# A change to a kernel

A Trainium2 kernel in Tile for eight cores. Each change is traced through the code before it is run; then its result is given, and at the end why.

## The inputs

From the reference program:

~~~python
kernel_name = 'mk_vit_tower_d1_tok_img2048_r4_ff6c5d'
~~~

The reference program's inputs, by name, type and shape, before any split over the cores:

~~~text
x: bfloat16 [16, 192, 64, 2]
L0_tok_log_dt: bfloat16 [192]
L0_tok_B_ri: bfloat16 [192, 64, 2]
L0_tok_inv_A_real: bfloat16 [192, 64]
L0_tok_A_imag: bfloat16 [192, 64]
L0_attn_Wq: bfloat16 [512, 512]
L0_attn_Wk: bfloat16 [512, 512]
L0_attn_Wv: bfloat16 [512, 1024]
L0_attn_Wg: bfloat16 [512, 1024]
L0_attn_Wo: bfloat16 [1024, 512]
L0_attn_g_norm_weight: bfloat16 [128]
L0_ffn_W_gate: bfloat16 [16, 512]
L0_ffn_W_qkv: bfloat16 [1536, 512]
~~~

## The kernel

This version passes the check below.

~~~python
import numpy as np
import ml_dtypes
import concourse.bass as bass
import concourse.tile as tile
from concourse import mybir
from concourse.libnrt import PhysicalAddress, get_dma_mask_from_physical, logical_to_physical_core_id
F32 = mybir.dt.float32
BF = mybir.dt.bfloat16
ALU = mybir.AluOpType
ACTF = mybir.ActivationFunctionType
AX = mybir.AxisListType
NCORES = 8
TL = 24
T = 192
HID = 512
GROUPS = [list(range(8))]
MAGIC = 12582912.0
TWO_PI = 6.283185
INV_2PI = float(1.0 / (2.0 * np.pi))
LAG = 3
SQA = (1,)
SAFE = 80.0
LJ = (1.0, 0.0, 128.0, 256.0, 384.0)
KSCALE = float(1.0 / np.sqrt(32.0))
def input_shard_spec():
    ax = ("core_a", "core_b", "hbm")
    return {
        "x": (None, ax, None, None),
        "L0_tok_log_dt": (ax,),
        "L0_ffn_W_qkv": (ax, None),
        "L0_tok_B_ri": (ax, None, None),
        "L0_tok_inv_A_real": (ax, None),
        "L0_tok_A_imag": (ax, None),
    }
def _bf(a):
    return np.ascontiguousarray(a.astype(ml_dtypes.bfloat16))
def _consts():
    p = np.arange(128)
    c = {}
    c["ident"] = np.eye(128, dtype=np.float32)
    c["nident"] = -np.eye(128, dtype=np.float32)
    swap = np.zeros((128, 128), np.float32)
    for m in range(128):
        swap[(m // 64) * 64 + ((m % 64) + 32) % 64, m] = 1.0
    c["swap"] = swap
    c["ones512"] = np.full((128, 128), 1.0 / 512, np.float32)
    c["m0"] = (p[None, :] >= p[:, None]).astype(np.float32)
    c["m2"] = c["m0"] * (p[None, :] // 64 == p[:, None] // 64)
    c["ones128"] = np.full((128, 128), 1.0 / 128, np.float32)
    sb = np.zeros((128, 8, 128), np.float32)
    for h in range(8):
        sb[h, h, :] = 1.0
    c["selb"] = sb.reshape(128, 1024)
    c["iota"] = np.tile(np.arange(16, dtype=np.float32)[None], (128, 1))
    names = ["ident", "nident", "ones512", "swap", "m0", "m2", "ones128", "selb", "iota"]
    offs, o = {}, 0
    for n in names:
        offs[n] = (o, c[n].shape[1])
        o += c[n].shape[1]
    cst = _bf(np.concatenate([c[n] for n in names], 1))
    bm = np.zeros((96, 5 * TL + TL * 128), np.float32)
    for g in range(3):
        for t in range(TL):
            for j, l in enumerate(LJ):
                bm[g * 32 + t, j * TL + t] = l
            bm[g * 32 + t, 5 * TL + t * 128:5 * TL + (t + 1) * 128] = np.arange(128)
    bm[24] = 1.0
    bmat = _bf(bm)
    li = np.zeros((128, 5, 64), np.float32)
    li[24, 3] = 0.25
    lhs0 = _bf(li.reshape(128, 320))
    d = np.arange(64)
    inv_freq = 1.0 / 10000.0 ** (np.arange(0, 64, 2) / 64.0)
    t = np.arange(T)
    fr = t[None, :] * inv_freq[d % 32][:, None]
    cos, sin = np.cos(fr), np.sin(fr) * np.where(d < 32, -1.0, 1.0)[:, None]
    rt = np.zeros((128, 4, 4, T), np.float64)
    for h in range(8):
        l2 = np.log2(1.0 - 2.0 ** (-5.0 - h))
        gq = 2.0 ** (l2 * t) / 8.0
        gk = 2.0 ** (-l2 * t)
        r = slice((h % 2) * 64, (h % 2) * 64 + 64)
        rt[r, 0, h // 2] = cos * gq
        rt[r, 1, h // 2] = sin * gq
        rt[r, 2, h // 2] = cos * gk
        rt[r, 3, h // 2] = sin * gk
    rope = _bf(rt.reshape(128, 4 * 4 * T).astype(np.float32))
    return cst, offs, bmat, rope, lhs0
def kernel(tc, ins, outs):
    nc = tc.nc
    out = outs[0]
    V, S, G, PE = nc.vector, nc.scalar, nc.gpsimd, nc.tensor
    cst_np, offs, bmat_np, rope_np, lhs0_np = _consts()
    cst_d = nc.inline_tensor(cst_np, name="k_cst")
    bmat_d = nc.inline_tensor(bmat_np, name="k_bmat")
    rope_d = nc.inline_tensor(rope_np, name="k_rope")
    lhs0_d = nc.inline_tensor(lhs0_np, name="k_lhs0")
    ic_np = np.zeros((128, 2), np.float32)
    ic_np[64:, 0] = 1.0
    ic_np[:64, 1] = 1.0
    ic_d = nc.inline_tensor(ic_np, name="k_ic")
    from contextlib import ExitStack
    with ExitStack() as es:
        cp = es.enter_context(tc.tile_pool(name="cp", bufs=1))
        es2 = ExitStack()
        sp_ = es2.enter_context(tc.tile_pool(name="ssm", bufs=1))
        pools = {"ps": es2.enter_context(tc.tile_pool(name="ps", bufs=8, space=bass.MemoryType.PSUM))}
        def bank(dt=F32):
            return pools["ps"].tile([128, 512 if dt == F32 else 1024], dt, name="bk" if dt == F32 else "bkb", tag="bk")
        def pair():
            return bank()[:, 0:384].rearrange("p (j t) -> p j t", j=2)
        warm = sp_.tile([128, 512], BF, name="warm")
        V.memset(warm[:], 0.0)
        wps = bank()
        for i in range(11):
            PE.matmul(out=wps[:], lhsT=warm[:, 0:128], rhs=warm[:], start=True, stop=True)
        S.preload_act_table_set("natural_log_exp_and_others")
        ldt = sp_.tile([TL, 1], BF, name="ldt")
        nc.sync.dma_start(out=ldt[:], in_=ins["L0_tok_log_dt"][:].rearrange("(t o) -> t o", o=1))
        prm = sp_.tile([TL, 2, 64], BF, name="prm")
        nc.sync.dma_start(out=prm[:, 1, :], in_=ins["L0_tok_inv_A_real"][:, :])
        nc.sync.dma_start(out=prm[:, 0, :], in_=ins["L0_tok_A_imag"][:, :])
        NB = 5 * TL + TL * 128
        bmat = sp_.tile([128, NB], BF, name="bmat")
        V.memset(bmat[96:128, :], 0.0)
        nc.sync.dma_start(out=bmat[0:96, 0:1144], in_=bmat_d[:, 0:1144])
        lhs = sp_.tile([128, 320], BF, name="lhs")
        nc.sync.dma_start(out=lhs[:], in_=lhs0_d[:, :])
        nc.sync.dma_start(out=bmat[0:96, 1144:], in_=bmat_d[:, 1144:])
        cst = cp.tile([128, cst_np.shape[1]], BF, name="cst")
        nc.sync.dma_start(out=cst[:, 0:384], in_=cst_d[:, 0:384])
        bri = sp_.tile([TL, 64, 2], BF, name="bri")
        nc.gpsimd.dma_start(out=bri[:], in_=ins["L0_tok_B_ri"][:, :, :])
        ic = sp_.tile([128, 2], F32, name="ic")
        nc.gpsimd.dma_start(out=ic[:], in_=ic_d[:, :])
        cx = sp_.tile([128, 3, 128], BF, name="cx")
        xf = ins["x"][:, :, :, :].rearrange("c t n r -> (c t) (n r)")
        nc.sync.dma_start(out=cx[:], in_=xf.rearrange("(k p) f -> p k f", p=128))
        eps = cp.tile([128, 1], F32, name="eps")
        G.memset(eps[:], 1e-5)
        def cc(name, rows=128):
            o, n = offs[name]
            return cst[0:rows, o:o + n]
        rope = cp.tile([128, 4, 4, T], BF, name="rope")
        wq = cp.tile([128, 4, 512], BF, name="wq")
        wkk = cp.tile([128, 4, 512], BF, name="wkk")
        wv = cp.tile([128, 4, 1024], BF, name="wv")
        wg = cp.tile([128, 4, 1024], BF, name="wg")
        wo = cp.tile([128, 8, 512], BF, name="wo")
        gt = [cp.tile([128, 8, 512], BF, name=f"gath{i}") for i in range(3)]
        wfT = cp.tile([128, 24, 4, 64], BF, name="wfT")
        wfq = cp.tile([128, 4, 512], BF, name="wfq")
        wsend = cp.tile([128, 832], BF, name="wsend")
        wgT = wsend[:, 768:832].rearrange("p (a c) -> p a c", a=4)
        gnw = cp.tile([128, 1], BF, name="gnw")
        def ld(t, n):
            nc.sync.dma_start(out=t[:], in_=ins[n][:, :].rearrange("(k p) f -> p k f", p=128))
        ld(wq, "L0_attn_Wq")
        ld(wkk, "L0_attn_Wk")
        wf0 = sp_.tile([128, 512], BF, name="wf0")
        nc.sync.dma_start(out=wf0[:], in_=ins["L0_ffn_W_qkv"][0:128, :])
        wf1 = sp_.tile([64, 512], BF, name="wf1")
        nc.sync.dma_start(out=wf1[:], in_=ins["L0_ffn_W_qkv"][128:192, :])
        wgate = sp_.tile([16, 512], BF, name="wgate")
        nc.sync.dma_start(out=wgate[:], in_=ins["L0_ffn_W_gate"][:, :])
        nc.sync.dma_start(out=cst[:, 384:], in_=cst_d[:, 384:])
        nc.sync.dma_start(out=rope[:], in_=rope_d[:, :].rearrange("p (w m t) -> p w m t", w=4, m=4))
        ld(wg, "L0_attn_Wg")
        ld(wv, "L0_attn_Wv")
        nc.sync.dma_start(out=gnw[:], in_=ins["L0_attn_g_norm_weight"][:].rearrange("(p o) -> p o", o=1))
        ident = cc("ident")
        recvn = [cp.tile([128, 8, 4 * TL], BF, name=f"recvn{b}") for b in range(2)]
        recvh = [cp.tile([128, 8, 4 * TL], BF, name=f"recvh{b}") for b in range(2)]
        es4 = ExitStack()
        col0 = es4.enter_context(tc.collective(replica_groups=GROUPS, shared_outs=[x[:] for x in recvn + recvh] + [wfT[:]], sems=5))
        def transpose_w():
            tp = bank(BF)
            o = tp[:, 0:768].rearrange("p (j a c) -> p j a c", j=3, a=4)
            for a in range(4):
                sl = slice(a * 128, (a + 1) * 128)
                PE.transpose(out=o[:, 0:2, a], in_=wf0[:, sl], identity=ident)
                PE.transpose(out=o[:, 2, a], in_=wf1[:, sl], identity=ident[0:64, 0:64])
                PE.transpose(out=tp[:, 768 + a * 16:768 + (a + 1) * 16], in_=wgate[:, sl], identity=ident[0:16, 0:16])
            return tp
        def actset(n):
            S.preload_act_table_set(n)
        dt = sp_.tile([TL, 1], F32, name="dt")
        S.activation(out=dt[:], in_=ldt[:], func=ACTF.Exp)
        ea = sp_.tile([TL, 64], F32, name="ea")
        S.activation(out=ea[:], in_=prm[:, 1, :], func=ACTF.Exp)
        src = sp_.tile([TL, 2, 64], F32, name="src")
        V.tensor_scalar(out=src[:, 0, :], in0=ea[:], scalar1=dt[:], scalar2=-1.0, op0=ALU.mult, op1=ALU.mult)
        u0 = sp_.tile([TL, 64], F32, name="u0")
        V.tensor_scalar(out=u0[:], in0=prm[:, 0, :], scalar1=dt[:], scalar2=INV_2PI, op0=ALU.mult, op1=ALU.mult)
        ur = sp_.tile([TL, 64], F32, name="ur")
        V.tensor_scalar(out=ur[:], in0=u0[:], scalar1=MAGIC, scalar2=-MAGIC, op0=ALU.add, op1=ALU.add)
        V.tensor_tensor(out=src[:, 1, :], in0=u0[:], in1=ur[:], op=ALU.subtract)
        def put(r, s3, eng):
            l5 = lhs[r:r + TL, :].rearrange("p (s n) -> p s n", n=64)
            if eng is V:
                V.tensor_copy(out=l5[:, 2:5], in_=s3[:, 1, :].unsqueeze(1).broadcast_to([TL, 3, 64]))
            else:
                S.activation(out=l5[:, 0:2], in_=s3[:, 0, :].unsqueeze(1).broadcast_to([TL, 2, 64]), func=ACTF.Copy)
        hi = sp_.tile([TL, 2, 64], BF, name="hi")
        V.tensor_copy(out=hi[:], in_=src[:])
        r1 = sp_.tile([TL, 2, 64], F32, name="r1")
        V.tensor_tensor(out=r1[:], in0=src[:], in1=hi[:], op=ALU.subtract)
        mid = sp_.tile([TL, 2, 64], BF, name="mid")
        V.tensor_copy(out=mid[:], in_=r1[:])
        lo = sp_.tile([TL, 2, 64], BF, name="lo")
        V.tensor_tensor(out=lo[:], in0=r1[:], in1=mid[:], op=ALU.subtract)
        for r, t_ in ((0, hi), (32, mid), (64, lo)):
            put(r, t_, S)
            put(r, t_, V)
        lhr, lhu, lhv = lhs[:, 0:128], lhs[:, 128:256], lhs[:, 192:320]
        def gm(a, b_, nm, op=ALU.mult):
            o = sp_.tile([TL, 64], F32, name=nm)
            G.tensor_tensor(out=o[:], in0=a, in1=b_, op=op)
            return o
        Ai, Br, Bi = prm[:, 0, :], bri[:, :, 0], bri[:, :, 1]
        a2s = gm(Ai, Ai, "a2s")
        e2s = gm(ea[:], ea[:], "e2s")
        den = gm(e2s[:], a2s[:], "den", ALU.add)
        rden = sp_.tile([TL, 64], F32, name="rden")
        rcp = V.reciprocal(out=rden[:], in_=den[:])
        x1 = gm(Bi, Ai, "x1")
        x2 = gm(Br, ea[:], "x2")
        n1 = gm(x1[:], x2[:], "n1", ALU.subtract)
        x3 = gm(Br, Ai, "x3")
        x4 = gm(Bi, ea[:], "x4")
        n2 = gm(x3[:], x4[:], "n2", ALU.add)
        nrden = sp_.tile([TL, 64], F32, name="nrden")
        G.tensor_scalar(out=nrden[:], in0=rden[:], scalar1=-1.0, scalar2=1.0, op0=ALU.mult, op1=ALU.mult)
        strip = sp_.tile([TL, 7, 64], F32, name="strip")
        G.tensor_tensor(out=strip[:, 1, :], in0=n1[:], in1=rden[:], op=ALU.mult)
        for blks, n_, rd in (((2, 6), n2, rden), ((0, 4), n2, nrden), ((3, 5), n1, nrden)):
            for k in blks:
                G.tensor_tensor(out=strip[:, k, :], in0=n_[:], in1=rd[:], op=ALU.mult)
        sthi = sp_.tile([TL, 7, 64], BF, name="sthi")
        G.tensor_copy(out=sthi[:], in_=strip[:])
        stlo = sp_.tile([TL, 7, 64], BF, name="stlo")
        G.tensor_tensor(out=stlo[:], in0=strip[:], in1=sthi[:], op=ALU.subtract)
        NS = 5 * TL
        spt = bank()
        for x, lw in enumerate((lhu, lhv)):
            PE.matmul(out=spt[:, x * NS:(x + 1) * NS], lhsT=lw, rhs=bmat[:, 0:NS], start=True, stop=True)
        rsm = sp_.tile([128, 2 * NS], BF, name="rsm")
        V.tensor_scalar(out=rsm[:], in0=spt[:, 0:2 * NS], scalar1=MAGIC, scalar2=-MAGIC, op0=ALU.add, op1=ALU.add)
        for x, lw in enumerate((lhu, lhv)):
            PE.matmul(out=spt[:, x * NS:(x + 1) * NS], lhsT=lw, rhs=bmat[:, 0:NS], start=True, stop=False)
            PE.matmul(out=spt[:, x * NS:(x + 1) * NS], lhsT=cc("nident"), rhs=rsm[:, x * NS:(x + 1) * NS], start=False, stop=True)
        spr = bank()
        PE.matmul(out=spr[:, 0:NS], lhsT=lhr, rhs=bmat[:, 0:NS], start=True, stop=True)
        Ds = sp_.tile([128, NS], F32, name="Ds")
        S.activation(out=Ds[:], in_=spr[:, 0:NS], func=ACTF.Exp)
        NCH, CT = 6, 4
        D = sp_.tile([128, TL * 128], BF, name="D")
        E2 = sp_.tile([128, TL, 128], BF, name="E2")
        vps = []
        lastD = None
        Cs = sp_.tile([128, 2, 16, TL], BF, name="Cs")
        tbl = sp_.tile([128, 2, 4, TL], F32, name="tbl")
        def c_tables():
            cps = bank(BF)[:, 0:768].rearrange("p (w x) -> p w x", w=2)
            for w in range(2):
                for k in range(3):
                    lw = cx[:, k, :].rearrange("p (n r) -> p r n", r=2)[:, w, :]
                    for s2 in range(2):
                        PE.transpose(out=cps[s2 * 64:(s2 + 1) * 64, w, k * 128:(k + 1) * 128], in_=lw, identity=ident)
            return cps
        def c_copy(w):
            o = Cs[:, w, :, :].rearrange("p (b d) t -> p d b t", b=2)
            S.activation(out=o, in_=cps[:, w].rearrange("p (d b t) -> p d b t", d=8, b=2), func=ACTF.Copy)
        def rp_(ch):
            c0 = NS + ch * 512
            rp = bank()
            PE.matmul(out=rp[:], lhsT=lhr, rhs=bmat[:, c0:c0 + 512], start=True, stop=True)
            return S.activation(out=D[:, ch * 512:(ch + 1) * 512], in_=rp[:], func=ACTF.Exp)
        def vp_(ch):
            vp = bank()
            c0 = NS + ch * 512
            PE.matmul(out=vp[:], lhsT=lhu, rhs=bmat[:, c0:c0 + 512], start=True, stop=True)
            rb = sp_.tile([128, 512], BF, name="rb", bufs=3)
            with tc.issue_after(rcp.ins):
                V.tensor_scalar(out=rb[:], in0=vp[:], scalar1=MAGIC, scalar2=-MAGIC, op0=ALU.add, op1=ALU.add)
            vps.append((vp, rb))
        def sub_(ch):
            vp, rb = vps[ch]
            c0 = NS + ch * 512
            PE.matmul(out=vp[:], lhsT=lhu, rhs=bmat[:, c0:c0 + 512], start=True, stop=False)
            PE.matmul(out=vp[:], lhsT=cc("nident"), rhs=rb[:], start=False, stop=True)
        for ch in range(NCH):
            vp_(ch)
            lastD = rp_(ch)
            if ch >= 2:
                sub_(ch - 2)
        sub_(NCH - 2)
        sub_(NCH - 1)
        tp8 = bank()
        for k, st in enumerate((0, 1, 5, 4, 5, 4, 2, 3)):
            for part in (sthi, stlo):
                PE.matmul(out=tp8[:, k * TL:(k + 1) * TL], lhsT=part[:, st:st + 2, :].rearrange("p s n -> p (s n)"), rhs=ident[0:TL, 0:TL], start=(part is sthi), stop=(part is stlo))
        V.tensor_scalar(out=tbl[:].rearrange("p x k t -> p (x k t)"), in0=tp8[:, 0:8 * TL], scalar1=2.0, scalar2=None, op0=ALU.mult)
        cps = c_tables()
        wtp = transpose_w()
        for _ in range(4):
            PE.matmul(out=spr[:], lhsT=warm[:, 0:128], rhs=warm[:], start=True, stop=True)
        with tc.issue_after(lastD.ins):
            actset("silu_and_others")
            ss = sp_.tile([128, 2, 5, TL], F32, name="ss")
            S.activation(out=ss[:].rearrange("p x j t -> p (x j t)"), in_=spt[:, 0:2 * NS], func=ACTF.Sin, scale=TWO_PI)
            X = sp_.tile([128, 2, 5, TL], F32, name="X")
            V.tensor_tensor(out=X[:], in0=ss[:], in1=Ds[:].rearrange("p (j t) -> p j t", j=5).unsqueeze(1).broadcast_to([128, 2, 5, TL]), op=ALU.mult)
            Xp = sp_.tile([128, 2, TL], F32, name="Xp")
            V.tensor_tensor(out=Xp[:], in0=X[:, :, 0, :], in1=ic[:].unsqueeze(2).broadcast_to([128, 2, TL]), op=ALU.subtract)
            pr = sp_.tile([128, 2, 4, TL], F32, name="pr")
            V.tensor_tensor(out=pr[:], in0=tbl[:], in1=Xp[:].unsqueeze(2).broadcast_to([128, 2, 4, TL]), op=ALU.mult)
            cf = sp_.tile([128, 4, TL], F32, name="cf")
            V.tensor_tensor(out=cf[:], in0=pr[:, 0], in1=pr[:, 1], op=ALU.add)
            y1 = sp_.tile([128, 2, 4, TL], F32, name="y1")
            V.tensor_tensor(out=y1[:], in0=X[:, 0, 1:5, :].unsqueeze(1).broadcast_to([128, 2, 4, TL]), in1=cf[:, 0:2].unsqueeze(2).broadcast_to([128, 2, 4, TL]), op=ALU.mult)
            y2 = sp_.tile([128, 2, 4, TL], F32, name="y2")
            V.tensor_tensor(out=y2[:], in0=X[:, 1, 1:5, :].unsqueeze(1).broadcast_to([128, 2, 4, TL]), in1=cf[:, 2:4].unsqueeze(2).broadcast_to([128, 2, 4, TL]), op=ALU.mult)
            YW = sp_.tile([128, 2, 4, TL], BF, name="YW")
            V.tensor_tensor(out=YW[:], in0=y1[:], in1=y2[:], op=ALU.add)
            LCH = 3
            lt = TL // LCH
            tsl = [slice(ch * lt, (ch + 1) * lt) for ch in range(LCH)]
            P12 = [[sp_.tile([128, 4, 16, lt], BF, name=f"P{ch}{w}") for w in range(2)] for ch in range(LCH)]
            def coef(ch):
                for w in range(2):
                    V.tensor_tensor(out=P12[ch][w][:], in0=Cs[:, w, :, tsl[ch]].unsqueeze(1).broadcast_to([128, 4, 16, lt]), in1=YW[:, w, :, tsl[ch]].unsqueeze(2).broadcast_to([128, 4, 16, lt]), op=ALU.mult)
            sns = []
            def sine(ch):
                sn = sp_.tile([128, 512], BF, name="sn", bufs=6)
                sns.append(sn)
                r = S.activation(out=sn[:], in_=vps[ch][0][:], func=ACTF.Sin, scale=TWO_PI)
                for _ in range(1 if ch < 3 else 0):
                    PE.matmul(out=spt[:], lhsT=warm[:, 0:128], rhs=sn[:], start=True, stop=True)
                return r
            def e2_(ch, eng):
                return eng.tensor_tensor(out=E2[:, ch * CT:(ch + 1) * CT, :].rearrange("p t b -> p (t b)"), in0=sns[ch][:], in1=D[:, ch * 512:(ch + 1) * 512], op=ALU.mult)
            sine(0)
            sine(1)
            c_copy(0)
            c_copy(1)
            for ch in range(2, NCH):
                lastS = sine(ch)
            for ch in range(3):
                lastP = e2_(ch, G)
            coef(0)
            e2_(3, V)
            coef(1)
            e2_(4, V)
            e2_(5, V)
            coef(2)
        sh = cp.tile([128, 16, 4, TL], BF, name="sh")
        sn_ = cp.tile([128, 16, 4, TL], BF, name="snrm")
        with tc.issue_after(lastS.ins):
            actset("natural_log_exp_and_others")
            kpss = []
            for ch in range(LCH):
                kps = bank()
                kpss.append(kps)
                for tt in range(lt):
                    for w in range(2):
                        PE.matmul(out=kps[:, tt * 64:(tt + 1) * 64], lhsT=E2[:, ch * lt + tt, :], rhs=P12[ch][w][:, :, :, tt].rearrange("p a c -> p (a c)"), start=(w == 0), stop=(w == 1))
                S.activation(out=sh[:, :, :, tsl[ch]].rearrange("p c a t -> p t a c"), in_=kps[:].rearrange("p (t a c) -> p t a c", t=lt, a=4), func=ACTF.Copy)
            hcs, vss = [], []
            for ch in range(LCH):
                ts = tsl[ch]
                mp = bank()
                for a in range(4):
                    PE.matmul(out=mp[:, 0:128], lhsT=cc("ones512"), rhs=sh[:, :, a, ts], start=(a == 0), stop=(a == 3))
                hc = sp_.tile([128, 16, 4, lt], BF, name="hc", bufs=3)
                V.tensor_tensor(out=hc[:], in0=sh[:, :, :, ts], in1=mp[:, 0:128].rearrange("p (c t) -> p c t", c=16).unsqueeze(2).broadcast_to([128, 16, 4, lt]), op=ALU.subtract)
                hcs.append(hc)
            for ch in range(LCH):
                hc = hcs[ch]
                sq = sp_.tile([128, 16, 4, lt], BF, name="sq", bufs=3)
                if ch in SQA:
                    S.activation(out=sq[:], in_=hc[:], func=ACTF.Square)
                else:
                    V.tensor_tensor(out=sq[:], in0=hc[:], in1=hc[:], op=ALU.mult)
                vp = bank()
                for a in range(4):
                    PE.matmul(out=vp[:, 0:128], lhsT=cc("ones512"), rhs=sq[:, :, a, :], start=(a == 0), stop=(a == 3))
                vss.append(vp)
            for ch in range(LCH):
                lnv = sp_.tile([128, 128], F32, name="lnv", bufs=3)
                S.activation(out=lnv[:], in_=vss[ch][:, 0:128], func=ACTF.Ln, bias=eps[:])
                rstd = sp_.tile([128, 16, lt], BF, name="rstd", bufs=3)
                lastL = S.activation(out=rstd[:].rearrange("p c t -> p (c t)"), in_=lnv[:], func=ACTF.Exp, scale=-0.5)
                V.tensor_tensor(out=sn_[:, :, :, tsl[ch]], in0=hcs[ch][:], in1=rstd[:].unsqueeze(2).broadcast_to([128, 16, 4, lt]), op=ALU.mult)
                for _ in range(2 if ch < 2 else 5):
                    PE.matmul(out=kpss[0][:], lhsT=warm[:, 0:128], rhs=sn_[:, :, :, tsl[ch]].rearrange("p c a t -> p (c a) t"), start=True, stop=True)
        with tc.issue_after(lastL.ins):
            actset("silu_and_others")
            S.activation(out=wsend[:], in_=wtp[:, 0:832], func=ACTF.Copy)
        xs = [(recvn[0], sn_, 0), (recvn[1], sn_, 1), (recvh[0], sh, 0), (recvh[1], sh, 1)]
        for (dst, sr, b), sem in zip(xs, col0.sems):
            col0.remote_dma_broadcast_einops(dst[:], sr[:, b * 8:(b + 1) * 8].rearrange("p d a t -> p d (a t)"), remote_sem=sem, rearrange="R p S f -> S p R f")
        col0.remote_dma_broadcast_einops(wfT[:].rearrange("p (r j) a c -> p r (j a c)", j=3), wsend[:, 0:768], remote_sem=col0.sems[4], repeat="R p f -> S p R f")
        col0.wait_inc(col0.sems[4], 16, acquire=[wfT[:]])
        for (dst, sr, b), sem in zip(xs, col0.sems):
            col0.wait_inc(sem, 16, acquire=[dst[:]])
        es4.close()
        es2.close()
        wks = [es.enter_context(tc.tile_pool(name=f"wk{u}", bufs=1, reuse_waits="tile")) for u in range(3)]
        pss = [es.enter_context(tc.tile_pool(name=f"ps{u}", bufs=(3, 3, 2)[u], space=bass.MemoryType.PSUM, reuse_waits="tile")) for u in range(3)]
        ksz = [cp.tile([128, 4, 128], BF, name=f"ksz{u}") for u in range(3)]
        vsa = [cp.tile([128, 33], BF, name=f"vsa{u}") for u in range(3)]
        p2f = cp.tile([128, 4224], BF, name="p2f")
        p2x = p2f[:].rearrange("p (b x) -> p b x", x=2112)[:, :, 0:2048].rearrange("p b (h z q) -> p h b z q", z=2, q=64)[:, :, :, 0, :]
        p2m = [p2f[:, b * 2048:(b + 1) * 2048].rearrange("p (h q) -> p h q", q=128) for b in range(2)]
        with tc.issue_after(lastP.ins):
            for u in range(3):
                G.memset(ksz[u][:], 0.0)
                G.memset(vsa[u][:, 32:33], 1.0)
            G.memset(p2f[:], 0.0)
            for g in gt:
                G.memset(g[:], 0.0)
        zgs = [cp.tile([128, 8, 128], BF, name=f"zg{u}") for u in range(3)]
        hns = [cp.tile([128, 4, 128], BF, name=f"hn{u}") for u in range(3)]
        hrs = [cp.tile([128, 4, 128], BF, name=f"hr{u}") for u in range(3)]
        def load_h(eng, dst, src, b):
            v = src[b][:].rearrange("p r (a t) -> p a r t", a=4)
            m, t = dst[b], dst[2][:, :, b * 64:(b + 1) * 64]
            eng.tensor_copy(out=m[:, :, 0:120].rearrange("p a (r t) -> p a r t", r=5), in_=v[:, :, 0:5, :])
            eng.tensor_copy(out=m[:, :, 120:128], in_=v[:, :, 5, 0:8])
            eng.tensor_copy(out=t[:, :, 0:16], in_=v[:, :, 5, 8:24])
            return eng.tensor_copy(out=t[:, :, 16:64].rearrange("p a (r t) -> p a r t", r=2), in_=v[:, :, 6:8, :])
        def bk4():
            return bank()[:].rearrange("p (m t) -> p m t", m=4)
        def proj(dst, w, col0, rhs, evac):
            for mq in range(dst.shape[1] // 4):
                pt = bk4()
                for j in range(4):
                    c = col0 + (mq * 4 + j) * 128
                    for a in range(4):
                        PE.matmul(out=pt[:, j], lhsT=w[:, a, c:c + 128], rhs=rhs[:, a, :], start=(a == 0), stop=(a == 3))
                r = evac(dst[:, mq * 4:mq * 4 + 4, :], pt)
            return r
        def acopy(o, i):
            return S.activation(out=o, in_=i, func=ACTF.Copy)
        def gate(u):
            return proj(zgs[u], wg, 0, hns[u], lambda o, i: S.activation(out=o, in_=i, func=ACTF.Silu))
        def rot(u, x, w, m=slice(0, 4)):
            if u < 2:
                return x, rope[:, w, :, 0:128]
            return x.rearrange("p m (b t) -> p m b t", b=2), rope[:, w, :, 128:192].unsqueeze(2).broadcast_to([128, 4, 2, 64])
        def qk(u):
            wk = wks[u]
            roped = []
            for wi, wt in ((0, wq), (2, wkk)):
                qb = wk.tile([128, 4, 128], BF, name="qb", tag="t15", bufs=3)
                r1 = wk.tile([128, 4, 128], BF, name="r1", tag="t15", bufs=3)
                r2 = wk.tile([128, 4, 128], BF, name="r2", tag="t15", bufs=3)
                proj(qb, wt, 0, hns[u], acopy)
                pt = bk4()
                for m in range(4):
                    PE.matmul(out=pt[:, m], lhsT=cc("swap"), rhs=qb[:, m, :], start=True, stop=True)
                x, tb = rot(u, qb[:], wi)
                V.tensor_tensor(out=rot(u, r1[:], wi)[0], in0=x, in1=tb, op=ALU.mult)
                x, tb = rot(u, pt, wi + 1)
                V.tensor_tensor(out=rot(u, r2[:], wi)[0], in0=x, in1=tb, op=ALU.mult)
                ro = cp.tile([128, 4, 128], BF, name=f"ro{wi}_{u}")
                V.tensor_tensor(out=ro[:], in0=r1[:], in1=r2[:], op=ALU.add)
                roped.append(ro)
            return roped
        qks, vss_ = [None] * 3, [None] * 3
        safe = cp.tile([128, 4], BF, name="safe")
        G.memset(safe[:], 1.0)
        safes = cp.tile([128, 8, 4], BF, name="safes")
        again, lasts = [], []
        kas = [cp.tile([128, 1], F32, name=f"ka{u}") for u in range(3)]
        guard = (cp.tile([128, 128], F32, name="kq"), cp.tile([128, 128], F32, name="qk_"), cp.tile([128, 16], F32, name="nm"),
                 cp.tile([128, 4], F32, name="xm"), cp.tile([128, 4, 128], F32, name="sc"), cp.tile([128, 2, 16], BF, name="nh"),
                 cp.tile([8, 2, 2, 128], BF, name="nT"))
        def true_max(u, p0, fq, mask):
            kq, qk_, nm, xm, sc, nh, nT = guard
            BIG = 1.0e30
            V.tensor_scalar(out=kq[:], in0=mask, scalar1=BIG, scalar2=-BIG, op0=ALU.mult, op1=ALU.add)
            tp = bank(BF)
            PE.transpose(out=tp[:, 0:128], in_=mask, identity=ident)
            V.tensor_scalar(out=qk_[:], in0=tp[:, 0:128], scalar1=BIG, scalar2=-BIG, op0=ALU.mult, op1=ALU.add)
            for m in range(4):
                pt = bk4()
                PE.matmul(out=pt, lhsT=fq[:, m, :], rhs=ksz[u][:], start=True, stop=True)
                V.tensor_tensor(out=sc[:], in0=pt, in1=qk_[:].unsqueeze(1).broadcast_to([128, 4, 128]), op=ALU.add)
                V.tensor_reduce(out=nm[:, m * 4:m * 4 + 4], in_=sc[:], axis=AX.X, op=ALU.max)
                if u == 2:
                    pt = bk4()
                    for b in range(2):
                        r = slice(b * 64, b * 64 + 64)
                        PE.matmul(out=pt[r], lhsT=fq[:, m, r], rhs=ksz[b][:], start=True, stop=True)
                    V.tensor_reduce(out=xm[:], in_=pt, axis=AX.X, op=ALU.max)
                    V.tensor_tensor(out=nm[:, m * 4:m * 4 + 4], in0=nm[:, m * 4:m * 4 + 4], in1=xm[:], op=ALU.max)
            V.tensor_scalar(out=nh[:, 0], in0=nm[:], scalar1=-1.0, scalar2=None, op0=ALU.mult)
            V.tensor_tensor(out=nm[:], in0=nm[:], in1=nh[:, 0], op=ALU.add)
            V.tensor_scalar(out=nh[:, 1], in0=nm[:], scalar1=-1.0, scalar2=None, op0=ALU.mult)
            tp = bank(BF)
            for i in range(2):
                for x in range(2):
                    PE.transpose(out=tp[0:8, (i * 2 + x) * 128:(i * 2 + x + 1) * 128], in_=nh[:, i, x * 8:x * 8 + 8], identity=ident)
            V.tensor_copy(out=nT[:].rearrange("p i x q -> p (i x q)"), in_=tp[0:8, 0:512])
            def less_max(o, h, q):
                for i in range(2):
                    PE.matmul(out=o, lhsT=cc("selb", 8)[:, (h % 8) * 128:(h % 8 + 1) * 128], rhs=nT[:, i, h // 8, q], start=False, stop=(i == 1))
            for m in range(4):
                if u == 2:
                    pt = bank()[:].rearrange("p (g b t) -> p g b t", g=4, b=2)
                    for g in range(4):
                        for b in range(2):
                            q = slice(b * 64, b * 64 + 64)
                            PE.matmul(out=pt[:, g, b], lhsT=ksz[b][:, g, :], rhs=fq[:, m, q], start=True, stop=False)
                            less_max(pt[:, g, b], m * 4 + g, q)
                    S.activation(out=p2x[:, m * 4:m * 4 + 4], in_=pt, func=ACTF.Exp)
                pt = bk4()
                for g in range(4):
                    PE.matmul(out=pt[:, g], lhsT=ksz[u][:, g, :], rhs=fq[:, m, :], start=True, stop=False)
                    less_max(pt[:, g], m * 4 + g, slice(0, 128))
                V.tensor_tensor(out=sc[:], in0=pt, in1=kq[:].unsqueeze(1).broadcast_to([128, 4, 128]), op=ALU.add)
                S.activation(out=p0[:, m * 4:m * 4 + 4, :], in_=sc[:], func=ACTF.Exp)
        def unit(u):
            wk, hn, zg = wks[u], hns[u], zgs[u]
            mask = cc("m0" if u < 2 else "m2")
            mask4 = mask.unsqueeze(1).broadcast_to([128, 4, 128])
            qks[u] = qr, kr = qk(u)
            yield
            v = cp.tile([128, 1024], BF, name=f"v{u}")
            vss_[u] = v
            for n in range(2):
                vp = bank()
                for a in range(4):
                    PE.matmul(out=vp[:], lhsT=hn[:, a, :], rhs=wv[:, a, n * 512:(n + 1) * 512], start=(a == 0), stop=(a == 3))
                acopy(v[:, n * 512:(n + 1) * 512], vp[:])
            yield
            s0 = wk.tile([128, 2, 4, 128], BF, name="s0", tag="tA")
            s2 = wk.tile([128, 2, 4, 2, 64], BF, name="s2") if u == 2 else None
            for e in range(2):
                r = slice(e * 64, e * 64 + 64)
                pt = bk4()
                for m in range(4):
                    PE.matmul(out=pt[:, m], lhsT=kr[r, m, :], rhs=qr[r, m, :], start=True, stop=True)
                V.tensor_tensor(out=s0[:, e], in0=pt, in1=mask4, op=ALU.mult)
                if u == 2:
                    pt = bank()[:].rearrange("p (m b t) -> p m b t", m=4, b=2)
                    for m in range(4):
                        for b in range(2):
                            PE.matmul(out=pt[:, m, b], lhsT=qks[b][1][r, m, :], rhs=qr[r, m, b * 64:(b + 1) * 64], start=True, stop=True)
                    acopy(s2[:, e], pt)
            yield
            z = wk.tile([128, 8, 128], BF, name="z")
            osqs = []
            for hh in range(2):
                pt = bk4()
                for j in range(4):
                    h = hh * 4 + j
                    e, m = h % 2, h // 2
                    hs = slice(h * 128, (h + 1) * 128)
                    PE.matmul(out=pt[:, j], lhsT=v[:, hs], rhs=s0[:, e, m, :], start=True, stop=(u < 2))
                    if u == 2:
                        for b in range(2):
                            PE.matmul(out=pt[:, j, b * 64:(b + 1) * 64], lhsT=vss_[b][:, hs], rhs=s2[:, e, m, b, :], start=False, stop=(b == 1))
                osq = wk.tile([128, 4, 128], BF, name=f"osq{hh}")
                S.activation(out=osq[:], in_=pt, func=ACTF.Square)
                V.tensor_tensor(out=z[:, hh * 4:hh * 4 + 4, :], in0=pt, in1=zg[:, hh * 4:hh * 4 + 4, :], op=ALU.mult)
                osqs.append(osq)
            z2 = wk.tile([128, 8, 128], BF, name="z2", tag="tA")
            for hh in range(2):
                ms = bank()
                PE.matmul(out=ms[:], lhsT=cc("ones128"), rhs=osqs[hh][:].rearrange("p j t -> p (j t)"), start=True, stop=True)
                lnm = wk.tile([128, 512], F32, name="lnm", tag="f2")
                S.activation(out=lnm[:], in_=ms[:], func=ACTF.Ln, bias=eps[:])
                rms = wk.tile([128, 512], BF, name=f"rms{hh}")
                S.activation(out=rms[:], in_=lnm[:], func=ACTF.Exp, scale=-0.5)
                V.tensor_tensor(out=z2[:, hh * 4:hh * 4 + 4, :].rearrange("p j t -> p (j t)"), in0=rms[:], in1=z[:, hh * 4:hh * 4 + 4, :].rearrange("p j t -> p (j t)"), op=ALU.mult)
            yield
            yield
            xp = bank()
            for a in range(4):
                PE.matmul(out=xp[:, a * 128:(a + 1) * 128], lhsT=hrs[u][:, a, :], rhs=ident, start=(a == 0), stop=False)
            for h in range(8):
                PE.matmul(out=xp[:], lhsT=z2[:, h, :], rhs=wo[:, h, :], start=False, stop=(h == 7))
            st = wk.tile([128, 6], F32, name="st")
            V.bn_stats(out=st[:], in_=xp[:])
            ag = wk.tile([128, 2], F32, name="ag")
            V.bn_aggr(out=ag[:], in_=st[:])
            lv = wk.tile([128, 1], F32, name="lv")
            S.activation(out=lv[:], in_=ag[:, 1:2], func=ACTF.Ln, bias=eps[:])
            rsd = wk.tile([128, 1], F32, name="rsd")
            S.activation(out=rsd[:], in_=lv[:], func=ACTF.Exp, scale=-0.5)
            xn = wk.tile([128, 512], BF, name="xn", tag="t15", bufs=3)
            V.tensor_scalar(out=xn[:], in0=xp[:], scalar1=ag[:, 0:1], scalar2=rsd[:], op0=ALU.subtract, op1=ALU.mult)
            x2 = wk.tile([128, 512], F32, name="x2")
            acopy(x2[:], xp[:])
            tp = bank(BF)
            for a in range(4):
                PE.transpose(out=tp[:, a * 128:(a + 1) * 128], in_=xn[:, a * 128:(a + 1) * 128], identity=ident)
            xnT = wk.tile([128, 4, 128], BF, name="xnT")
            V.tensor_copy(out=xnT[:].rearrange("p a c -> p (a c)"), in_=tp[:, 0:512])
            yield
            gp = bank()
            for a in range(4):
                PE.matmul(out=gp[:, 0:16], lhsT=xnT[:, a, :], rhs=wgT[:, a, :], start=(a == 0), stop=(a == 3))
            mx = wk.tile([128, 8], F32, name="mx")
            V.max(out=mx[:], in_=gp[:, 0:16])
            mi = wk.tile([128, 8], mybir.dt.uint32, name="mi")
            V.max_index(out=mi[:], in_max=mx[:], in_values=gp[:, 0:16])
            mif = wk.tile([128, 1], F32, name="mif")
            V.tensor_copy(out=mif[:], in_=mi[:, 0:1])
            ind = wk.tile([128, 2, 16], F32, name="ind")
            V.tensor_scalar(out=ind[:, 0], in0=cc("iota"), scalar1=mif[:], scalar2=KSCALE, op0=ALU.is_equal, op1=ALU.mult)
            V.tensor_scalar(out=ind[:, 1], in0=cc("iota"), scalar1=mif[:], scalar2=None, op0=ALU.is_equal)
            nmx = wk.tile([128, 1], F32, name="nmx")
            V.tensor_scalar(out=nmx[:], in0=mx[:, 0:1], scalar1=-1.0, scalar2=None, op0=ALU.mult)
            eg = wk.tile([128, 16], F32, name="eg")
            esum = wk.tile([128, 1], F32, name="esum")
            S.activation(out=eg[:], in_=gp[:, 0:16], func=ACTF.Exp, bias=nmx[:], accum_out=esum[:])
            top = wk.tile([128, 1], F32, name="top")
            V.reciprocal(out=top[:], in_=esum[:])
            yield
            sel = []
            for w in range(2):
                pt = bank()
                for a in range(4):
                    PE.matmul(out=pt[:], lhsT=xnT[:, a, :], rhs=wfT[:, (w + 1) * 8:(w + 2) * 8, a, :], start=(a == 0), stop=(a == 3))
                mk = wk.tile([128, 32, 16], BF, name=f"mk{w}", tag="t15", bufs=3)
                V.tensor_tensor(out=mk[:], in0=pt[:].rearrange("p (h d) -> p d h", h=16), in1=ind[:, w].unsqueeze(1).broadcast_to([128, 32, 16]), op=ALU.mult)
                sl = wk.tile([128, 32], BF, name=f"sel{w}")
                if w == 0:
                    with nc.allow_low_precision("one nonzero term"):
                        V.tensor_reduce(out=sl[:], in_=mk[:], axis=AX.X, op=ALU.add)
                sel.append((mk, sl))
            fq = wk.tile([128, 4, 128], BF, name="fq")
            proj(fq, wfq, 0, xnT, acopy)
            yield
            tp = bank(BF)
            PE.transpose(out=tp[0:32, 0:128], in_=sel[0][1][:], identity=ident)
            for g in range(4):
                r = slice(g * 32, g * 32 + 32)
                if g % 2:
                    acopy(ksz[u][r, g, :], tp[0:32, 0:128])
                else:
                    V.tensor_copy(out=ksz[u][r, g, :], in_=tp[0:32, 0:128])
            with nc.allow_low_precision("one nonzero term"):
                V.tensor_reduce(out=sel[1][1][:], in_=sel[1][0][:], axis=AX.X, op=ALU.add)
            V.tensor_scalar(out=vsa[u][:, 0:32], in0=sel[1][1][:], scalar1=top[:], scalar2=None, op0=ALU.mult)
            qa = wk.tile([128, 1], F32, name="qa")
            V.tensor_reduce(out=qa[:], in_=fq[:], axis=AX.XY, op=ALU.max, apply_absolute_value=True)
            V.tensor_reduce(out=kas[u][:], in_=ksz[u][:], axis=AX.XY, op=ALU.max, apply_absolute_value=True)
            if u == 2:
                for b in range(2):
                    V.tensor_tensor(out=kas[2][:], in0=kas[2][:], in1=kas[b][:], op=ALU.max)
            bp = bank()
            PE.matmul(out=bp[:, 0:1], lhsT=qa[:].broadcast_to([128, 128]), rhs=kas[u][:], start=True, stop=True)
            V.tensor_scalar(out=safe[:, u:u + 1], in0=bp[:, 0:1], scalar1=SAFE, scalar2=None, op0=ALU.is_le)
            if u == 2:
                col = cols[0]
                col.remote_dma_broadcast_einops(safes[:], safe[:], remote_sem=col.sems[4], repeat="R p f -> S p R f")
                col.wait_inc(col.sems[4], 16, acquire=[safes[:]])
            yield
            p0 = wk.tile([128, 16, 128], BF, name="p0")
            for m in range(4):
                if u == 2:
                    pt = bank()[:].rearrange("p (g b t) -> p g b t", g=4, b=2)
                    for g in range(4):
                        for b in range(2):
                            PE.matmul(out=pt[:, g, b], lhsT=ksz[b][:, g, :], rhs=fq[:, m, b * 64:(b + 1) * 64], start=True, stop=True)
                    S.activation(out=p2x[:, m * 4:m * 4 + 4], in_=pt, func=ACTF.Exp)
                pt = bk4()
                for g in range(4):
                    PE.matmul(out=pt[:, g], lhsT=ksz[u][:, g, :], rhs=fq[:, m, :], start=True, stop=True)
                pc = p0[:, m * 4:m * 4 + 4, :]
                S.activation(out=pc, in_=pt, func=ACTF.Exp)
                V.tensor_tensor(out=pc, in0=pc, in1=mask4, op=ALU.mult)
            yield
            again.append((u, p0, fq, x2))
            yield from attend(u, p0, x2, cols[0])
        def to_rank0(col, dst, src, sem):
            for arm in tc.SwitchCoreId([mybir.EngineType.Pool], n=128):
                base = arm.logical - arm.logical % NCORES
                phys = [logical_to_physical_core_id(base + r, arm.node_id_4) for r in range(NCORES)]
                me = arm.logical % NCORES
                to = PhysicalAddress.from_phys(phys[0], node_id=arm.node_id_4)
                masks = [get_dma_mask_from_physical(p, phys[0]) for p in phys]
                col.remote_dma(dst[:, me, :], src, remote_sem=sem, pid=to.pnc, routing_id=to.rid, dma_engine_mask=masks[me])
                if me == 0:
                    col.wait_inc(sem, sum(bin(m).count("1") for m in masks), acquire=[dst])
        od = out[:, :, :].rearrange("(r b) t f -> b t r f", b=2)
        def attend(u, p0, x2, col=None):
            wk = wks[u]
            yn = wk.tile([128, 512], F32, name="yn", tag="f2")
            npc = 2 if u == 2 else 1
            w = 512 // npc
            ots = [wk.tile([128, w], BF, name=f"ot{i}") for i in range(npc)]
            dsts = [gt[u][:].rearrange("p r f -> p (r f)")[:, i * 8 * w:(i + 1) * 8 * w].rearrange("p (r f) -> p r f", r=8) for i in range(npc)]
            for hh in range(2):
                yp = bank()
                for j in range(8):
                    h = hh * 8 + j
                    o = yp[:, j * 33:j * 33 + 33]
                    PE.matmul(out=o, lhsT=p0[:, h, :], rhs=vsa[u][:], start=True, stop=(u < 2))
                    if u == 2:
                        for b in range(2):
                            PE.matmul(out=o, lhsT=p2m[b][:, h, :], rhs=vsa[b][:], start=False, stop=(b == 1))
                yv = yp[:, 0:264].rearrange("p (h d) -> p h d", d=33)
                rc = wk.tile([128, 8, 1], F32, name=f"rc{hh}")
                V.reciprocal(out=rc[:], in_=yv[:, :, 32:33])
                V.tensor_tensor(out=yn[:, hh * 256:(hh + 1) * 256].rearrange("p (h d) -> p h d", d=32), in0=yv[:, :, 0:32], in1=rc[:].broadcast_to([128, 8, 32]), op=ALU.mult)
                if hh + npc >= 2:
                    i = hh + npc - 2
                    f = slice(i * w, (i + 1) * w)
                    last = (V if u == 2 else G).tensor_tensor(out=ots[i][:], in0=yn[:, f], in1=x2[:, f], op=ALU.add)
                    lasts.append(last)
                    if col is not None:
                        to_rank0(col, dsts[i], ots[i][:], col.sems[u + i])
                        store(u, i, w, dsts[i])
            if col is None:
                with tc.collective(replica_groups=GROUPS, shared_outs=[gt[u][:]], sems=npc) as col:
                    for i in range(npc):
                        col.remote_dma_broadcast_einops(dsts[i], ots[i][:], remote_sem=col.sems[i], repeat="R p f -> S p R f")
                    for i in range(npc):
                        col.wait_inc(col.sems[i], 16, acquire=[dsts[i]])
                for i in range(npc):
                    store(u, i, w, dsts[i])
            yield
        def store(u, i, w, src):
            f = slice(i * w, (i + 1) * w)
            if u < 2:
                nc.sync.dma_start(out=od[u, 0:128, :, f], in_=src)
            else:
                for b in range(2):
                    nc.sync.dma_start(out=od[b, 128:192, :, f], in_=src[b * 64:(b + 1) * 64])
        def use(u):
            pools["ps"] = pss[u]
        gens = [unit(u) for u in range(3)]
        load_h(V, hns, recvn, 0)
        lastH = load_h(V, hns, recvn, 1)
        with tc.issue_after(lastH.ins):
            V.memset(wo[:, 0, 0:1], 0.0)
        ld(wo, "L0_attn_Wo")
        load_h(G, hrs, recvh, 0)
        load_h(G, hrs, recvh, 1)
        gnf = cp.tile([128, 1], F32, name="gnf")
        G.tensor_copy(out=gnf[:], in_=gnw[:])
        for h in range(8):
            G.tensor_scalar(out=wo[:, h, :], in0=wo[:, h, :], scalar1=gnf[:], scalar2=1.0, op0=ALU.mult, op1=ALU.mult)
        use(0)
        next(gens[0])
        gate(0)
        use(1)
        gate(1)
        use(2)
        lastG = gate(2)
        with tc.issue_after(lastG.ins):
            actset("natural_log_exp_and_others")
            use(0)
            next(gens[0])
            for a in range(4):
                G.tensor_copy(out=wfq[:, a, :].rearrange("p (j c) -> p j c", j=8), in_=wfT[:, 0:8, a, :])
            es3 = ExitStack()
            cols = [es3.enter_context(tc.collective(replica_groups=GROUPS, shared_outs=[g[:] for g in gt] + [safes[:]], sems=5))]
            nst = [1, 0, 0]
            def step(u):
                use(0 if u == 2 and nst[2] >= 6 else u)
                nst[u] += 1
                try:
                    next(gens[u])
                except StopIteration:
                    nst[u] = 99
            while nst[0] < 99:
                step(0)
            while nst[1] < 99 or nst[2] < 99:
                if nst[1] < 99:
                    step(1)
                if nst[1] >= nst[2] + LAG and nst[2] < 99:
                    step(2)
            es3.close()
            with tc.issue_after(lasts[3].ins):
                allsafe = cp.tile([1, 1], mybir.dt.int32, name="allsafe")
                V.tensor_reduce(out=allsafe[:], in_=safes[0:1], axis=AX.XY, op=ALU.min)
            rv = nc.values_load(allsafe[:], min_val=0, max_val=1)
            with tc.If(rv < 1):
                for u, p0, fq, x2 in again[:]:
                    use(u)
                    true_max(u, p0, fq, cc("m0" if u < 2 else "m2"))
                for u, p0, fq, x2 in again[:]:
                    use(u)
                    for _ in attend(u, p0, x2):
                        pass
~~~

## The check

Each version is built for the chip and then run in the instruction-level simulator with its race detector on. The run must end, and the outputs must be finite and agree with the reference within bounds. A version can fail by a data race, a semaphore race, a deadlock, NaN or inf, wrong values, a read of memory that it has not written, or a refusal by the build. The simulator fills memory that was never written with NaN and refuses most reads of bytes that still belong to an earlier tile. Tile gives a tile its slot at its first write; tiles of one tag take their slots in the order in which the code first writes them, while other ready work may be reordered; a deadlock over slots is found when the kernel is built.

## Change 1, to the kernel above

~~~diff
--- before.py
+++ after.py
@@ -300,11 +300,8 @@
         for k, st in enumerate((0, 1, 5, 4, 5, 4, 2, 3)):
             for part in (sthi, stlo):
                 PE.matmul(out=tp8[:, k * TL:(k + 1) * TL], lhsT=part[:, st:st + 2, :].rearrange("p s n -> p (s n)"), rhs=ident[0:TL, 0:TL], start=(part is sthi), stop=(part is stlo))
-        V.tensor_scalar(out=tbl[:].rearrange("p x k t -> p (x k t)"), in0=tp8[:, 0:8 * TL], scalar1=2.0, scalar2=None, op0=ALU.mult)
         cps = c_tables()
         wtp = transpose_w()
-        for _ in range(4):
-            PE.matmul(out=spr[:], lhsT=warm[:, 0:128], rhs=warm[:], start=True, stop=True)
         with tc.issue_after(lastD.ins):
             actset("silu_and_others")
             ss = sp_.tile([128, 2, 5, TL], F32, name="ss")
@@ -313,6 +310,7 @@
             V.tensor_tensor(out=X[:], in0=ss[:], in1=Ds[:].rearrange("p (j t) -> p j t", j=5).unsqueeze(1).broadcast_to([128, 2, 5, TL]), op=ALU.mult)
             Xp = sp_.tile([128, 2, TL], F32, name="Xp")
             V.tensor_tensor(out=Xp[:], in0=X[:, :, 0, :], in1=ic[:].unsqueeze(2).broadcast_to([128, 2, TL]), op=ALU.subtract)
+            V.tensor_scalar(out=tbl[:].rearrange("p x k t -> p (x k t)"), in0=tp8[:, 0:8 * TL], scalar1=2.0, scalar2=None, op0=ALU.mult)
             pr = sp_.tile([128, 2, 4, TL], F32, name="pr")
             V.tensor_tensor(out=pr[:], in0=tbl[:], in1=Xp[:].unsqueeze(2).broadcast_to([128, 2, 4, TL]), op=ALU.mult)
             cf = sp_.tile([128, 4, TL], F32, name="cf")
@@ -367,7 +365,7 @@
                         PE.matmul(out=kps[:, tt * 64:(tt + 1) * 64], lhsT=E2[:, ch * lt + tt, :], rhs=P12[ch][w][:, :, :, tt].rearrange("p a c -> p (a c)"), start=(w == 0), stop=(w == 1))
                 S.activation(out=sh[:, :, :, tsl[ch]].rearrange("p c a t -> p t a c"), in_=kps[:].rearrange("p (t a c) -> p t a c", t=lt, a=4), func=ACTF.Copy)
             hcs, vss = [], []
-            for ch in range(LCH):
+            def center(ch):
                 ts = tsl[ch]
                 mp = bank()
                 for a in range(4):
@@ -375,7 +373,8 @@
                 hc = sp_.tile([128, 16, 4, lt], BF, name="hc", bufs=3)
                 V.tensor_tensor(out=hc[:], in0=sh[:, :, :, ts], in1=mp[:, 0:128].rearrange("p (c t) -> p c t", c=16).unsqueeze(2).broadcast_to([128, 16, 4, lt]), op=ALU.subtract)
                 hcs.append(hc)
-            for ch in range(LCH):
+                PE.matmul(out=kpss[0][:], lhsT=warm[:, 0:128], rhs=hc[:].rearrange("p c a t -> p (c a t)"), start=True, stop=True)
+            def square(ch):
                 hc = hcs[ch]
                 sq = sp_.tile([128, 16, 4, lt], BF, name="sq", bufs=3)
                 if ch in SQA:
@@ -386,6 +385,12 @@
                 for a in range(4):
                     PE.matmul(out=vp[:, 0:128], lhsT=cc("ones512"), rhs=sq[:, :, a, :], start=(a == 0), stop=(a == 3))
                 vss.append(vp)
+            center(0)
+            center(1)
+            square(0)
+            center(2)
+            square(1)
+            square(2)
             for ch in range(LCH):
                 lnv = sp_.tile([128, 128], F32, name="lnv", bufs=3)
                 S.activation(out=lnv[:], in_=vss[ch][:, 0:128], func=ACTF.Ln, bias=eps[:])
~~~

### Trace

1. The diff, hunk by hunk.
 - Hunk 1 removes the `V.tensor_scalar` that evacuates `tp8` into `tbl`, and the four warm matmuls into `spr[:]`.
 - Hunk 2 puts the same `tbl` evacuation after `Xp` and before `pr`, inside `issue_after(lastD.ins)`. It touches `tp8` (tag `bk`) and `tbl`.
 - Hunk 3 turns the centering loop into `def center(ch)`, touching `mp` (tag `bk`) and `hc`.
 - Hunk 4 adds a matmul in `center` from `warm` and `hc` into `kpss[0]`, and turns the squaring loop into `def square(ch)`, touching `sq` and `vp` (tag `bk`).
 - Hunk 5 calls center 0, center 1, square 0, center 2, square 1, square 2.

2. `tbl`: is it still written before its first read? The only reader is `pr`, `in0=tbl[:]`. The moved line stands directly before `pr` and writes all 2·4·24 = 192 columns from `tp8[:, 0:8 * TL]`, also 192. `tp8` is filled by k = 0..7, columns k·24 to k·24+24, each with `start` on `sthi` and `stop` on `stlo`. Each pair finishes its sum before the next start clears the bank's bits, so no open group is damaged. `tbl` comes from `sp_`, open until `es2.close()`. The operand is one PSUM input into SBUF fp32, which VectorE may take. The read closes on the moved line itself.

3. Does the enclosing `issue_after` create a cycle for the moved line? Its edge goes to instructions on the engine of `lastD`, a ScalarE activation. The `tbl` line is on VectorE, so it gains no edge. If VectorE keeps code order, `tbl` follows `X`, which needs `ss` (Sin of `spt`) and `Ds`, and `Xp`, which needs `ic`. None of those needs `tp8`, `cps` or `wtp`.

4. PSUM slots: pool `ps` has 8 banks under one tag. First writes go `wps`, `spt`, `spr`, then vp0, rp0, ... vp5, rp5, then `tp8`, `cps`, `wtp`. `wps` ends after its 11 matmuls. `spr`, with its four late matmuls gone, ends at `Ds`.
 - First trip: `spt`, vp0, rp0 make 3, plus at most `spr`.
 - Middle, vp3: `spt`, vp0 to vp3 are 5, rp3 is the sixth.
 - Last, vp5: `spt`, vp0 to vp4, rp4 are 7, vp5 is the eighth. rp5 needs rp4's bank, freed by its Exp, or `spr`'s had it lingered, which is freed by `Ds`.

 In the old code `spr` carried later writers, so at rp5 the count would be `spt`, `spr`, six vp and rp5 = 9, unless the warm matmuls were scheduled early. They depended only on `Ds` having read `spr` and on `warm`, so they were ready work and could go ahead. Their removal lowers the pressure.

5. Does the longer life of `tp8` block slots for ever? After `lastD`, rp5's bank goes to `tp8`: `spt`, six vp, `tp8` = 8. `cps` must then wait. Two events can free a bank: `tbl` reading `tp8`, or `sine(0)` reading vp0. `sine(0)` needs vp0 after `sub_(0)`, the silu set, and a `sn` buffer (6 for 6 tiles). `sub_(0)` precedes `tp8` in code and needs only `rb` 0. Neither event needs `cps`. `wtp` takes the next bank, from `tp8`, vp0 or vp1. `c_copy` comes after `sine(1)` in code and needs only `cps`. The `spt` warm matmuls behind each of the first three sines feed nobody; they only prolong `spt`. No cycle is found.

6. `rb` has 3 buffers: vp3's `rb` takes the slot of `rb` 0, freed by `sub_(0)`, traced at ch = 2, before vp3. Untouched by the diff, and consistent.

7. Slots in the later part. `wtp` lives to `wsend`; `kpss[0]` lives to the last warm matmuls of the rstd loop, as before. First writes: kps0, kps1, kps2, mp0, mp1, vs0, mp2, vs1, vs2. kps1 and kps2 end at their copies into `sh`. Even before any release of these, `wtp`, kps0 to kps2, mp0, mp1, vs0 and mp2 make 8; vs1 then waits for kps1, which its copy frees without any `center`, or for mp0, freed by hc0. At the rstd loop the lasting tiles are `wtp`, kps0 and three vs = 5. The reordering gives no deadlock: vs0 needs `sq` 0, which needs hc0, which needs mp0, all written earlier.

8. The new matmul: `out=kpss[0][:]` is 128 × 512 fp32, exactly one 2 KiB bank. `rhs` is `hc` of [128, 16, 4, 8], dense, merged to 512 columns, bf16. `lhsT` is `warm[:, 0:128]`, bf16 and zeroed by `V.memset(warm[:], 0.0)`. K = 128 on both. TensorE reads SBUF and writes PSUM, so the operands are legal and N is at the limit of 512, not over.

9. Can it destroy live data in `kpss[0]`? Its consumer is the ch = 0 Copy into `sh`. All three copies are traced before `center(0)`, so the write follows that read as a tracked write-after-read on one tile; the PSUM section of the Trainium skill warns that TensorE writing against a ScalarE read of one bank collides, and here the copy and the matmul share that tile, on which Tile serializes two engines. `kpss[0]` is read by nothing after that. `start=True` clears bits only in its own bank, in which no accumulation group is open, the kps groups of ch 0 having ended before the copy. The mp and vs groups lie in other live tiles, hence other banks.

10. Is `hc` fully written before that matmul? `V.tensor_tensor(out=hc[:], ...)` writes all 512 columns on the preceding lines, and the matmul carries the dependency. Values are finite, times zero weights, so no NaN appears. `hc` and `sq` keep 3 buffers for 3 tiles each, so no slot of theirs is reused.

11. Names and order. `center` appends to `hcs` in order 0, 1, 2; `square(0)` reads `hcs[0]` after `center(0)`, `square(2)` reads `hcs[2]` after `center(2)`. `vss` is appended 0, 1, 2, matching `vss[ch]` in the rstd loop. `ts`, `mp`, `hc`, `sq`, `vp` become local to the functions; the later loop uses `hcs[ch]` and `vss[ch]`, and `attend` and `unit` assign their own. `kpss`, `tsl`, `lt`, `sh` are bound before the first call. Both functions are called inside `issue_after(lastS.ins)`, so the Square stays behind the sines on ScalarE as before.

12. Removed waits: the dropped `spr` matmuls had no reader, and no semaphore line is in the diff. `es2.close()` still comes after every accessor.

13. Weighing: every dataflow is preserved and the slot counts fit. The riskiest new access is the matmul into `kpss[0]`, closed by the Copy of `kps` into `sh` traced before `center(0)` on the same tile; next is the longer hold on `tp8`, closed by `sine(0)` and `tbl` needing no later bank. The forecast is that the version passes.

Verdict before the run: it passes the check (chance of passing: 90 in 100).

### Result

The version passed the check.

## Why change 1 passed

A near version deadlocked:

~~~text
concourse.bass_interp.DeadlockException: Deadlock detected!
Tile bk_293 (needed by I-294, InstMatmult from kernel.py::277) is waiting for a slot of tag 'bk' (without tag= or offset=, a tile's tag is its name) of pool 'ps' (bufs=8); all of that tag's slots are held by bk_231, bk_240, bk_248, bk_255, bk_262, bk_271, bk_280, bk_289.
If the tiles on a line above must be live at the same time, raise bufs= for their tag or give some of them another tag.
Core 0, ins I-295, InstActivation from kernel.py::278 deadlocked waiting for instruction I-294, InstMatmult from kernel.py::277 to complete in instruction I-295
[cut]
~~~

From that version to this one:

~~~diff
--- before.py
+++ after.py
@@ -303,6 +303,4 @@
         cps = c_tables()
         wtp = transpose_w()
-        for _ in range(4):
-            PE.matmul(out=spr[:], lhsT=warm[:, 0:128], rhs=D[:, 2560:3072], start=True, stop=True)
         with tc.issue_after(lastD.ins):
             actset("silu_and_others")
~~~

The riskiest place is tag `bk` (8 slots) when `rp_(5)` asks for a bank. `spt` and the six `vp` tiles are held then: the sines that drain them come later, and `sine` is behind `lastD`, the Exp of `rp_(5)`. That is 7 slots, leaving one for `rp`. So `spr` must be free by then. Here its last access is the `Ds` Exp, which needs no later bank.

The near version kept `spr` alive with four matmuls whose `rhs=D[:, 2560:3072]` is chunk 5 of `D` (5·512 = 2560), written by that same Exp. `spt`, `spr` and six `vp` make the eight holders the message lists. Counted from the hunk headers, lines 277 and 278 are the matmul and the Exp of `rp_`; with six `vp` tiles already held, `bk_293` is the `rp` bank of chunk 5, and I-295 the Exp waiting for it. `spr` could not go before `D`, `D` not before a bank. The rule, stated by the message: a tile waits while all its tag's slots are held.

In the kernel before the change the same four matmuls read `rhs=warm[:]`, ready long before, so `spr` could be released without `D`.

The moved `tbl` line only lengthens the hold on `tp8`, and precedes its reader `pr`. The filler matmul into `kpss[0]` follows that tile's only reader, the Copy into `sh`.

The trace in hindsight. Step 4 decided it: it counted `spt`, six `vp` and one `rp` as 8, and saw that a late `spr` makes 9, which is the near version's deadlock. Its account of the old matmuls, needing only `Ds` and `warm`, is correct.

Step 11 is false in "`attend` and `unit` assign their own": of the five names only `vp` is assigned, in `unit`; `attend` uses none. Nothing depends on it, since no later line reads the old bindings.

The pass settles for the build the doubts of steps 5 and 7, that the longer `tp8` hold and the reordered `mp` and `vp` tiles close no slot cycle. The chip was not run.

To carry over. When filler matmuls on an old PSUM tile are added, removed or given new operands, recount the tag's slots at the fullest point and check that no operand that keeps the tile alive comes from work still waiting for a slot of that tag.
